# A change to a kernel

A Trainium2 kernel in raw Bass. Each change is traced through the code before it is run; then its result is given, and at the end why.

## The inputs

From the reference program:

~~~python
kernel_name = 'mk_decoder_preln_d1_seqx_r8_393b5d'
~~~

The reference program's inputs, by name, type and shape:

~~~text
x: float32 [16, 128, 256]
ctx_512: float32 [16, 128, 64]
L0_attn_Wq: float32 [256, 2048]
L0_attn_Wk: float32 [256, 512]
L0_attn_Wv: float32 [256, 512]
L0_attn_Wo: float32 [2048, 256]
L0_attn_lam: float32 [16]
L0_xattn_Wq: float32 [2048, 256]
L0_xattn_w_kc_q: float32 [16, 128, 192]
L0_xattn_w_kc_kv: float32 [16, 128, 64]
L0_xattn_W_qr: float32 [16, 192, 64]
L0_xattn_W_kr: float32 [16, 64, 64]
L0_xattn_Wo: float32 [256, 2048]
L0_ffn_gate_w: float32 [16, 256]
L0_ffn_w1: float32 [16, 352, 256]
L0_ffn_w2: float32 [16, 256, 176]
L0_ffn_shared_w1: float32 [704, 256]
L0_ffn_shared_w2: float32 [256, 352]
~~~

## The kernel

This version passes the check below. Parts that the changes do not touch are left out, as marked.

~~~python
import concourse.bass as bass
from concourse import mybir
from contextlib import ExitStack
B, S, DM = 16, 128, 256
KT = DM // 128
CB = 4
NC = B // CB
CW = CB * S
H, HG = 16, 4
NG = H // HG
UN = B
WINDOW = 64
QH = S // 2
SW = HG * S * 3 // 4
# ... lines 15 to 17 left out
XQ, XC = 192, 64
XT = HG * XQ // 128
XP = HG // 2
E, EI, SI, TOPK = 16, 176, 352, 6
# ... lines 22 to 25 left out
RB_QR = RB_KCQ + HG * XQ
# ... lines 27 to 50 left out
def expert_rows(tile):
    at, end = 128 * tile, 128 * tile + 128
    while at < end:
        e = at // EI
        to = min(end, EI * (e + 1))
        yield e, at - 128 * tile, to - 128 * tile
        at = to
def spread_dmas(g):
    return sum(len(list(expert_rows(c_tile(g, t)))) for t in range(SH_N if g == 0 else 0, TG))
def wait(eng, sem, value):
    if isinstance(value, int) and value <= 0:
        return
    eng.wait_ge(sem, value)
def decoder_kernel(nc, x, ctx_in, in_wqk, in_wv, in_wo, in_lam, in_taba, in_rawb, in_tabb, in_kvtab,
# ... lines 65 to 68 left out
    def sem(name):
        return ctx.enter_context(nc.semaphore(name))
    def sb(stack, name, shape, dt=f32):
        return stack.enter_context(nc.sbuf_tensor(name, shape, dt))
    with ctx:
# ... lines 74 to 84 left out
        idb = sb(ctx, "idb", [128, 128], bf16)
        maskf = sb(ctx, "maskf", [128, 128])
        maskb = sb(ctx, "maskb", [128, SW], bf16)
# ... lines 88 to 105 left out
        taba = sb(am, "taba", [128, 6, S])
        ktmp = sb(am, "ktmp", [128, 2, CW])
# ... lines 108 to 112 left out
        qab = sb(am, "qab", [128, 2, 2, HG, CW])
        ea = sb(am, "ea", [128, 2, 2, HG * S])[:, :, :, 0:SW]
        kva = sb(am, "kva", [128, 2, 3, CW])
# ... lines 116 to 168 left out
        ps = ctx.enter_context(nc.psum_tensor("ps", [128, 8, 512], f32))
        def bank(n):
            return ps[:, n, :]
        def quads(ap):
            return ap.rearrange("p (h k) -> p h k", k=S)
# ... lines 174 to 178 left out
        ln_tp, ln_f = sem("ln_transposed"), sem("ln_feature_major")
        ln_h, ln_l, ln_l2 = sem("ln_high"), sem("ln_low_first_tile"), sem("ln_low_second_tile")
        a_raw, a_tab = sem("a_raw_loaded"), sem("a_tables_loaded")
        a_wvl, a_wld = sem("a_wv_loaded"), sem("a_weights_loaded")
# ... lines 183 to 189 stand in the diff
        a_df, a_re, a_dd = sem("a_difference"), sem("a_clipped"), sem("a_denominator")
        a_cb, a_dn = sem("a_norm_ready"), sem("a_weights_normed")
        a_tp, a_pt, a_pv = sem("a_transposed"), sem("a_pt_ready"), sem("a_pv")
        a_woh, a_wol, a_ol = sem("a_wo_high"), sem("a_wo_low"), sem("a_o_low")
# ... lines 194 to 209 left out
        c_z, c_g, c_u = sem("c_gate_constants"), sem("c_gate_done"), sem("c_up_done")
        c_cd, c_cw = sem("c_comb_stored"), [sem("c_comb_spread_even"), sem("c_comb_spread_odd")]
        c_sg, c_hs, c_h = sem("c_silu"), sem("c_silu_comb"), sem("c_hidden_ready")
        c_hr, c_l = sem("c_hidden_high"), sem("c_hidden_low")
# ... lines 214 to 222 stand in the diff
                   ("final", 12, 0): [("prep", 0)], ("final", 12, 1): [("prep", 1)],
                   ("final", 13, 0): [("prep", 2)], ("final", 13, 1): [("prep", 3)], ("final", 13, 2): [("prep", 4)],
                   ("final", 14, 0): [("prep", 5)], ("final", 14, 1): [("ln", 5, 0)], ("final", 14, 2): [("ln", 5, 1)],
# ... lines 226 to 240 left out
        def bcast(tab):
            return tab.unsqueeze(1).broadcast_to([128, CB, S])
# ... lines 243 to 256 left out
        def b_split(ap, h):
            first, at = b_rows(h)
            return [ap[:, first:first + 2, :, at:at + 64],
                    ap[:, 4 + first // 2, :, at:at + 64].rearrange("p k (j a) -> p j k a", j=2)]
# ... lines 261 to 265 left out
        def b_slot(u, s, final=False):
# ... lines 267 to 293 left out
        A_S, B_S = [ps[:, 0:2, :], ps[:, 2:4, :]], ps[:, 0:2, 0:XP * S].rearrange("q i (p k) -> q i p k", k=S)
        def early(ap):
            return ap[..., 0:XP * QH].rearrange("... (p k) -> ... p k", k=QH)
        def late(ap):
            return ap[..., XP * QH:SW].rearrange("... (p k) -> ... p k", k=S)
        def a_blocks(ap):
            return [early(ap)[..., p, :] for p in range(XP)] + [late(ap)[..., p, :] for p in range(XP)]
        def by_head(ap):
            return ap.rearrange("p h (b q) -> p b h q", b=2)
        def by_block(ap):
            return ap.rearrange("p (b h q) -> p b h q", b=2, q=QH)
        PTB, OB, YB, PJ, QRB = 4, 5, 6, 7, 7
        C_G, C_U, C_X = [2, 3], [4, 5], [6, 7]
        def ln_bank(c, kt):
            return 2 * (c % 2) + kt
        def ex_before(g, c, t):
            if c < 0:
                g, c = g - 1, c + NC
            if isinstance(g, int) and g <= 0:
# ... lines 313 to 320 left out
        def _(sp):
            for c in range(NC):
# ... lines 323 to 328 left out
                if c == 1:
                    sp.dma_start(taba[:, :, :], in_taba).then_inc(a_tab, 16)
                    for at in (0, QH):
                        sp.dma_start(maskf[at:at + QH, 0:QH], mask[0:QH, 0:QH]).then_inc(s_mask, 16)
                        sp.dma_start(masku[at:at + QH, :], mask[QH:S, :]).then_inc(s_mask, 16)
                    sp.dma_start(wv[:, :, :], in_wv).then_inc(a_wvl, 16)
            sp.dma_start(nlam[:, :], in_lam).then_inc(a_wld, 16)
            sp.dma_start(wo[:, :, :], in_wo).then_inc(a_wld, 16)
            for g in range(NG):
                if g < NG - 1:
# ... lines 339 to 348 stand in the diff
            sp.wait_ge(a_vf, NG * NC)
            sp.wait_ge(a_pf, NG * NC * AW)
            sp.wait_ge(a_k, NG * NC)
            sp.dma_start(kvin[:, :, :], ctx_in.rearrange("b p d -> p b d")).then_inc(b_ctx, 16)
            sp.dma_start(kvtab[:, :, :], in_kvtab).then_inc(b_ctx, 16)
            for at in (0, 64):
                sp.dma_start(tabb[at:at + 64, 0, :, :], in_tabb[0:64, 0]).then_inc(b_ctx, 16)
                sp.dma_start(tabb[at:at + 32, 1, :, :], in_tabb[96:128, 0]).then_inc(b_ctx, 16)
                sp.dma_start(tabb[at + 32:at + 64, 1, :, :], in_tabb[0:32, 1]).then_inc(b_ctx, 16)
                sp.dma_start(tabb[at:at + 32, 2, :, :], in_tabb[64:96, 0]).then_inc(b_ctx, 16)
                sp.dma_start(tabb[at + 32:at + 64, 2, :, :], in_tabb[32:64, 1]).then_inc(b_ctx, 16)
            sp.wait_ge(s_cst2, 2)
            sp.dma_start(gw[:, :, 0:E], in_gate).then_inc(c_gws, 16)
            def cross(taken):
                sp.wait_ge(b_if, taken + 1)
                for at in range(0, 128, 32):
                    to = at + 32 if at % 64 == 0 else at - 32
                    sp.dma_start(qsw[to:to + 32, :, :], qcs[at:at + 32, 0:2, 1, :]).then_inc(b_sw, 16)
# ... lines 367 to 383 left out
            def store_comb(r):
                sp.wait_ge(c_cc, 1)
                for j in range(CB):
                    at = CW * r + S * j
                    sp.dma_start(comb_d[:, at:at + S], combt[E * j:E * (j + 1), r, :]).then_inc(c_cd, 16)
            def spread(g, c):
# ... lines 390 to 393 left out
                wait(sp, c_hs, 0 if (g, c) == (0, 0) else ex_before(g, c - 1, 0))
# ... lines 395 to 414 left out
        def _(pe):
# ... lines 416 to 448 left out
            def a_project(g_to, c, item, fresh, turns=1):
                if turns > 1:
                    wait(pe, a_pf, item + 1 - turns)
                elif item == AV + 1:
                    pe.wait_ge(a_vf, (g_to * NC + c) + 1)
                elif item == 0 and AV == AN - 1:
                    pe.wait_ge(a_vf, g_to * NC + c)
                else:
                    wait(pe, a_pf, (g_to * NC + c) * AW + a_tile(item))
                to = PJ - (item % turns if turns > 1 else 0)
                if item == AV:
                    for j in range(CB):
                        tok = slice(S * (CB * c + j), S * (CB * c + j + 1))
                        for kt in range(KT):
                            last = pe.matmul(quads(bank(to))[:, j, :], xnf[:, kt, tok],
                                             wv[:, kt, bass.ds(g_to * 128, 128)], start=kt == 0, stop=kt == KT - 1)
                else:
                    if fresh:
                        pe.wait_ge(a_lo, g_to * AW + (a_tile(item) + 1))
                    t = slice(128 * a_tile(item), 128 * a_tile(item) + 128)
                    last = three_pass(bank(to), lambda kt: wah[:, kt, t], lambda kt: wal[:, kt, t], c)
                last.then_inc(a_pj, 1)
            def a_unit(g, u, first=False, final=False, drain=False):
                n, c, j = g * UN + u, u // CB, u % CB
                def slot(s):
                    if not drain and (j, s) in A_SLOT and not (final and c == NC - 1):
# ... lines 475 to 477 left out
                        if first and not ahead and A_SLOT[j, s] == 0:
                            ln_ready(c + 1)
                        a_project(g + 1 if ahead else g, (c + 1) % NC, A_SLOT[j, s], ahead)
                    for what in A_EXTRA.get((a_part(first, final, drain), u, s), []):
# ... lines 482 to 489 left out
                        else:
                            ahead = [i for k, i in A_SLOT.items() if k <= (j, s)]
                            if final and c == NC - 1:
                                ahead = []
                            pe.wait_ge(a_pf, (g * NC + (c + 1)) * AW + len([i for i in ahead if i != AV]))
# ... lines 495 to 504 left out
                    for kt in range(KT):
                        ln_turn(2, kt, OB + kt)
                if not drain:
# ... lines 508 to 527 stand in the diff
                    pe.wait_ge(a_dn, n - 1)
                    wait(pe, a_pt, n - 2)
                    if first and u == 2:
                        pe.wait_ge(ln_h, 2 * 2 + KT)
                    if first and u == 2:
                        pe.wait_ge(a_ptz, 1)
                    for p in range(XP):
                        pe.transpose(quads(bank(PTB))[0:QH, p, :], early(ea[:, u % 2, 0, :])[:, p, :], idf[:, :])
                    for p in range(XP):
                        last = pe.transpose(quads(bank(PTB))[:, XP + p, :], late(ea[:, u % 2, 0, :])[:, p, :], idf[:, :])
                    last.then_inc(a_tp, 1)
                slot(1)
                if two:
                    w = (u - 2) % UN
                    pe.wait_ge(a_pt, n - 1)
                    wait(pe, a_ol, n - 2)
                    pe.matmul(bank(OB), quads(kva[:, (w // CB) % 2, 2, :])[:, w % CB, :],
                              pt[:, u % 2, :, :], start=True, stop=True).then_inc(a_pv, 1)
                if not (first and u < 3):
# ... lines 547 to 549 left out
                    wait(pe, a_y, n - 3)
                    for h in range(HG):
                        for i, (o_, w_) in enumerate(((oah, woh), (oah, wol), (oal, woh))):
                            last = pe.matmul(ps[:, YB, 0:DM], o_[:, (u - 3) % 2, h, :], w_[:, h, :],
                                             start=h == 0 and i == 0, stop=h == HG - 1 and i == 2)
                    last.then_inc(a_wo, 1)
                slot(2)
            def b_prep(g_to, t, bk):
                pe.wait_ge(b_raw_s, g_to * 16 + 16)
                if t < HG:
# ... lines 560 to 564 left out
                for k in range(XT // 2):
                    for h, a, w, row in b_segments(XT // 2 * (t - HG) + k):
                        p, i = h // 2, h % 2
                        at = RB_QR + 2 * p * 2 * XQ + XQ * i + a
                        last = pe.matmul(bk[row:row + w, 128 * k:128 * (k + 1)], raw_b[:, at:at + w],
                                         raw_b[:, RB_KR + 128 * p:RB_KR + 128 * (p + 1)], start=True, stop=True)
                return last
            def b_contract(g_to, c, n, steps):
                q = g_to * NC + c
                pe.wait_ge(b_rp, XT // 2 * q + (1 if steps[0] == 0 else 3))
                if steps[0] == 0:
                    wait(pe, b_if, n - 1)
                    wait(pe, b_qs, q)
# ... lines 578 to 587 left out
            def b_do(g_to, c, what, n):
                kind, t = what
                bk = bank(2 + n_par(n))
                wait(pe, b_if, n - 1)
                if kind == "prep":
                    b_prep(g_to, t, bk).then_inc(b_it, 1)
                    return
                if kind == "qr":
                    b_contract(g_to, c, n, (1, 2)).then_inc(b_it, 1)
                    return
                if kind == "qb":
                    if c == 0:
                        pe.wait_ge(b_if, prep_of(g_to, t) + 1)
# ... lines 601 to 616 left out
            def b_unit(g, u, first=False, final=False, drain=False):
                n, c, j = g * UN + u, u // CB, u % CB
                def slot(s):
# ... lines 620 to 638 left out
                    for what in b_slot(u, s, final):
                        ahead = c == NC - 1 or what[0] == "prep"
                        g_to = g + 1 if ahead and what[0] != "wco" else g
# ... lines 642 to 644 left out
                if not drain:
# ... lines 646 to 648 left out
                    wait(pe, b_ex, n)
                    for p in range(XP):
                        for i in range(2):
                            for q in range(2):
                                d, at = slice(64 * i, 64 * i + 64), S * j + 64 * q
# ... lines 654 to 657 left out
                if two:
                    pe.wait_ge(b_dn, n - 1)
                    wait(pe, b_pt, n - 2)
# ... lines 661 to 664 left out
                if not (first and u < 3):
# ... lines 666 to 668 left out
                    wait(pe, b_y, n - 3)
# ... lines 670 to 674 left out
                if two:
                    w = (u - 2) % UN
                    pe.wait_ge(b_pt, n - 1)
                    wait(pe, b_ol, n - 2)
# ... lines 679 to 687 left out
            def c_gate(g, k, c, t):
# ... lines 689 to 691 left out
                if isinstance(g, int) and g == 0 and t == 0:
                    ln_ready(2 * NC + c)
                wait(pe, c_sg, v - 1)
                three_pass(bank(C_G[k % 2]), lambda kt: wch[:, t, 128 * kt:128 * (kt + 1)],
                           lambda kt: wcl[:, t, 128 * kt:128 * (kt + 1)], c).then_inc(c_g, 1)
            def c_up(g, k, c, t):
                v = g * (NC * TG) + k
                wait(pe, c_h, v - 1)
                three_pass(bank(C_U[k % 2]), lambda kt: wch[:, t, 256 + 128 * kt:384 + 128 * kt],
                           lambda kt: wcl[:, t, 256 + 128 * kt:384 + 128 * kt], c).then_inc(c_u, 1)
            def c_logits():
                pe.wait_ge(c_gws, 16)
                pe.wait_ge(ln_h, 3 * NC * KT)
                for kt in range(KT):
                    for c in range(NC):
                        last = pe.matmul(ps[EQ * c:EQ * (c + 1), C_X[0], :], gw[:, kt, :], xnf[:, kt, CW * c:CW * (c + 1)],
                                         start=kt == 0, stop=kt == KT - 1, skip_group_check=True)
                last.then_inc(c_lg, 1)
            def c_token_major():
                pe.wait_ge(c_lt, 1)
                for j in range(CB):
                    last = pe.transpose(quads(bank(C_X[1]))[:, j, :], glt[:, S * j:S * (j + 1)], idf[:, :])
# ... lines 714 to 721 left out
            for c in range(len(A_START)):
# ... lines 723 to 725 left out
                    ln_ready(0)
                for item in A_START[c]:
                    if item == AV:
# ... lines 729 to 734 stand in the diff
                a_unit(0, u, first=True)
            for g in range(1, NG - 1):
                for u in range(UN):
# ... lines 738 to 760 left out
            def c_down(v, par, g, c, t):
                pe.wait_ge(c_l, v + 1)
                begin, end = c_ends(g, c, t)
                if begin:
                    wait(pe, c_y, c_runs(g, c, t))
                for j in range(CB):
                    for i, (h_, w_) in enumerate(((hhh, wch), (hhh, wcl), (hhl, wch))):
                        last = pe.matmul(ps[:, j // 2, DM * (j % 2):DM * (j % 2 + 1)],
                                         h_[:, par, S * j:S * (j + 1)], w_[:, t, 2 * KT * 128:RC_T],
                                         start=begin and j % 2 == 0 and i == 0, stop=end and i == 2,
                                         skip_group_check=True)
                last.then_inc(c_dn, 1)
            def c_unit(g, k, c, t, before):
                v = g * (NC * TG) + k
                first = isinstance(g, int) and g == 0
# ... lines 776 to 805 left out
        def _(dve):
            def ln_stats(m):
# ... lines 808 to 821 left out
                dve.tensor_scalar(veps[:, CB * c:CB * (c + 1)], mv[:, CB * c:CB * (c + 1), 1], LN_EPS, None,
                                  ALU.add).then_inc(ln_var, 1)
            def ln_norm(m):
                c = m % NC
                dve.wait_ge(ln_rs, m + 1)
                wait(dve, ln_tp, 2 * (m - 2) + 2)
                for j in range(CB):
                    b = CB * c + j
                    last = dve.tensor_scalar(xnt[:, c % 2, j, :], x_sb[:, b, :], mv[:, b, 0:1], rstd[:, b:b + 1],
                                             ALU.subtract, ALU.mult)
                last.then_inc(ln_xt, 1)
            def ln_low(m):
                tok = slice(CW * (m % NC), CW * (m % NC + 1))
# ... lines 835 to 846 left out
            def a_take(g_to, c, item, turns=1):
                chunk = g_to * NC + c
                if item == AV:
                    return
# ... lines 851 to 857 stand in the diff
                                                 taba[at:at + 64, 3, :].unsqueeze(1).broadcast_to([64, CB, S]),
                                                 ALU.mult)
# ... lines 860 to 868 stand in the diff
                if i == 0:
                    dve.wait_ge(b_ctx, 16 * 12)
                    for d in (0, half):
                        dve.tensor_tensor(kvt[:, :, d:d + half], kvin[:, :, half - d:XC - d],
                                          kvtab[:, 1, d:d + half].unsqueeze(1).broadcast_to([128, B, half]),
                                          ALU.mult).then_inc(b_kv, 1)
                elif i == 1:
                    dve.wait_ge(a_pv, NG * UN - CB)
                    dve.tensor_tensor(kvr[:, :, 0, :], kvin[:, :, :],
                                      kvtab[:, 0, :].unsqueeze(1).broadcast_to([128, B, XC]), ALU.mult).then_inc(b_kv, 1)
                else:
                    dve.wait_ge(b_kv, 3)
                    dve.tensor_tensor(kvr[:, :, 0, :], kvr[:, :, 0, :], kvt[:, :, :], ALU.add).then_inc(b_kv, 1)
# ... lines 882 to 886 left out
            def a_ratio(n, par):
                dve.wait_ge(a_r2, n + 1)
                dve.tensor_tensor(ratio[:, par, :], rec2[:, par, :], sums[:, par, 0:4], ALU.mult).then_inc(a_rt, 1)
            def a_rho(n, par, g):
                dve.wait_ge(a_rt, n + 1)
                dve.tensor_tensor(rho[:, par, :], ratio[:, par, :], nlams[:, bass.ds(g * HG, HG)], ALU.mult)\
                   .then_inc(a_rh, 1)
            def a_diff(n, par):
                dve.wait_ge(a_rh, n + 1)
                for h, (e0, e1) in enumerate(zip(a_blocks(ea[:, par, 0, :]), a_blocks(ea[:, par, 1, :]))):
                    last = dve.scalar_tensor_tensor(out=e0, in0=e1, scalar=rho[:, par, h:h + 1], in1=e0,
                                                    op0=ALU.mult, op1=ALU.add)
                last.then_inc(a_df, 1)
            def a_den(n, par):
                dve.wait_ge(a_re, n + 1)
                dve.scalar_tensor_tensor(out=den[:, par, :], in0=sums[:, par, 0:4], scalar=DIFF_EPS,
                                         in1=rsum[:, par, :], op0=ALU.mult, op1=ALU.add).then_inc(a_dd, 1)
# ... lines 904 to 906 left out
            def add_x(b, done, n, added):
                dve.wait_ge(done, n + 1)
                dve.tensor_tensor(x_sb[:, b, :], ps[:, YB, 0:DM], x_sb[:, b, :], ALU.add).then_inc(added, 1)
            def a_unit(g, u, first=False, final=False, drain=False):
# ... lines 911 to 913 left out
                def slot(s):
                    if not drain and (j, s) in A_SLOT and not (final and c == NC - 1):
# ... lines 916 to 932 left out
                if not (first and u < 3) and not (drain and u >= 3):
                    dve.wait_ge(a_o, n - 2)
                    wait(dve, a_wo, n - 4)
# ... lines 936 to 939 left out
                if not drain:
                    dve.wait_ge(a_sc, n + 1)
                    wait(dve, a_ex, n - 1)
# ... lines 943 to 1004 left out
            def b_unit(g, u, first=False, final=False, drain=False):
                n = g * UN + u
                def slot(s):
                    if drain:
                        return
                    for what in b_slot(u, s, final):
                        to = ("qr", (u // CB + 1) % 2) if what[0] == "qr" else what
# ... lines 1012 to 1014 left out
                if not (first and u < 3) and not (drain and u >= 3):
                    dve.wait_ge(b_o, n - 2)
                    wait(dve, b_wo, n - 4)
# ... lines 1018 to 1020 left out
                if not drain:
                    dve.wait_ge(b_sc, n + 1)
                    wait(dve, b_ex, n - 1)
                    dve.tensor_reduce(negmax[:, u % 2, 0:HG].rearrange("q (i p) -> q i p", i=2), B_S, axis=AX.X,
                                      op=ALU.max, negate=True).then_inc(b_mx, 1)
                if not (first and u < 1) and not (drain and u >= 1):
                    par = (u - 1) % 2
                    dve.wait_ge(b_ex, n)
                    wait(dve, b_dn, n - 2)
                    dve.reciprocal(rsum[:, par, :], sums[:, par, 0:HG]).then_inc(b_rs, 1)
# ... lines 1031 to 1065 left out
            def gate_take():
                dve.wait_ge(c_lm, 1)
                src = ps[:, C_X[1], :].rearrange("p (j c e) -> p c j e", j=CB, c=NC)[:, :, :, 0:E]
                step(dve.tensor_copy(gl[:, :, :].rearrange("p (c j) e -> p c j e", j=CB), src))
            def gate(i):
                flat = "p b e -> p (b e)"
                def over_e(ap):
                    return ap.unsqueeze(2).broadcast_to([128, B, E])
                thr = g8[:, :, TOPK - 1:TOPK].broadcast_to([128, B, E])
                if i == 0:
                    step(dve.tensor_reduce(gmx[:, :], gl[:, :, :], axis=AX.X, op=ALU.max, negate=True))
                    step(dve.tensor_tensor(gl[:, :, :], gl[:, :, :], over_e(gmx[:, :]), ALU.add))
                elif i == 1:
                    dve.wait_ge(c_ge, 1)
                    step(dve.tensor_reduce(gsum[:, :], ge[:, :, :], axis=AX.X, op=ALU.add))
                    step(dve.reciprocal(grec[:, :], gsum[:, :]))
                    step(dve.tensor_tensor(gp[:, :, :], ge[:, :, :], over_e(grec[:, :]), ALU.mult))
# ... lines 1083 to 1085 left out
                else:
                    step(dve.tensor_tensor(ggt[:, :, :], gp[:, :, :], thr, ALU.is_gt))
                    step(dve.tensor_tensor(geq[:, :, :], gp[:, :, :], thr, ALU.is_equal))
                    step(dve.tensor_reduce(gn[:, :], ggt[:, :, :], axis=AX.X, op=ALU.add))
                    step(dve.tensor_scalar(glim[:, :], gn[:, :], -1.0, float(TOPK), ALU.mult, ALU.add))
                    step(dve.tensor_tensor_scan(gcum[:, :, :].rearrange(flat), gone[:, :, :].rearrange(flat),
                                                geq[:, :, :].rearrange(flat), 0.0, ALU.mult, ALU.add))
                    step(dve.tensor_tensor(gcum[:, :, :], gcum[:, :, :], over_e(glim[:, :]), ALU.is_le))
                    step(dve.tensor_tensor(gcum[:, :, :], gcum[:, :, :], geq[:, :, :], ALU.mult))
                    step(dve.tensor_tensor(gcum[:, :, :], gcum[:, :, :], ggt[:, :, :], ALU.add))
                    step(dve.tensor_tensor(gp[:, :, :], gp[:, :, :], gcum[:, :, :], ALU.mult))
# ... lines 1097 to 1101 left out
            dve.wait_ge(a_tab, 16)
            ln_norm(1)
            dve.wait_ge(s_const, 16)
            dve.wait_ge(s_mask, 64)
            dve.tensor_copy(idb[:, :], idf[:, :]).then_inc(s_cst, 1)
# ... lines 1107 to 1113 stand in the diff
                a_take(0, 0, item, turns=A_TURNS)
            ln_low(1)
            for item in A_START[1]:
                a_take(0, 0, item, turns=A_TURNS)
            dve.wait_ge(a_pf, AW)
            dve.memset(quads(bank(PTB))[QH:S, 0:XP, :], 0.0).then_inc(a_ptz, 1)
            ln_stats(2)
            dve.wait_ge(a_wld, 32)
            for i in range(2):
                rows = slice(QH * i, QH * i + QH)
                of_head = nlam[rows, :].rearrange("r (g p i) -> r g p i", p=XP, i=2)[:, :, :, i]
                dve.tensor_scalar(nlams[rows, :].rearrange("r (g b p) -> r g b p", b=2, p=XP),
                                  of_head.unsqueeze(2).broadcast_to([QH, NG, 2, XP]), -1.0, None, ALU.mult)\
# ... lines 1127 to 1153 left out
            def c_add(v, c, added):
                dve.wait_ge(c_dn, v + 1)
                for i in range(2):
                    dst = x_sb[:, CB * c + 2 * i:CB * c + 2 * i + 2, :].rearrange("p b d -> p (b d)")
                    last = dve.tensor_tensor(dst, bank(i), dst, ALU.add)
                last.then_inc(c_y, 1)
            def c_unit(g, k, c, t):
# ... lines 1161 to 1166 left out
                dve.tensor_tensor(hh[:, par, :], bank(C_U[par]), sg[:, par, :], ALU.mult).then_inc(c_h, 1)
# ... lines 1168 to 1187 left out
        def _(act):
            def copy(dst, src):
                return act.activation(dst, src, ACT.Copy)
            def ln_take(m, kt, bk):
                tok = slice(CW * (m % NC), CW * (m % NC + 1))
# ... lines 1193 to 1199 left out
            def a_high(g_to, tile):
                act.wait_ge(a_raw, g_to * 16 + 16)
                copy(a_split_tile(wah, tile), a_raw_tile(tile)).then_inc(a_hi, 1)
            def a_take_v(g_to, c, turns=1):
                act.wait_ge(a_pj, (g_to * NC + c) * AN + (AV + 1))
                copy(quads(kva[:, c % 2, 2, :]), quads(bank(PJ - AV % turns))).then_inc(a_vf, 1)
            def exps(n, u, maps, mx, ex, free, dst):
                par = u % 2
                act.wait_ge(mx, n + 1)
                wait(act, free, n - 1)
                for m in range(maps):
                    for h in range(HG):
                        i = m * HG + h
                        src = a_blocks(A_S[par][:, m, :])[h] if maps == 2 else B_S[:, h // XP, h % XP, :]
                        last = act.activation(dst(m, h), src, ACT.Exp, bias=negmax[:, par, i:i + 1],
                                              accum_out=sums[:, par, i:i + 1])
                last.then_inc(ex, 1)
            def a_unit(g, u, first=False, final=False, drain=False):
                n, c, j = g * UN + u, u // CB, u % CB
                def slot(s):
                    item = A_SLOT.get((j, s))
# ... lines 1221 to 1227 left out
                    for what in A_EXTRA.get((a_part(first, final, drain), u, s), []):
                        if what[0] == "ln":
                            ln_take(what[1], what[2], PJ)
                        elif what[0] == "prep":
                            b_take(0, 0, what, what[1], None, bank(PJ))
                        elif what[0] == "kt2":
# ... lines 1234 to 1240 stand in the diff
                        act.wait_ge(a_wld, 32)
                    wait(act, a_wo, n - 3)
                    copy(woh[:, :, :], wo[:, bass.ds(g * HG, HG), :]).then_inc(a_woh, 1)
                slot(0)
                two = not (first and u < 2) and not (drain and u >= 2)
                if two:
                    act.wait_ge(a_tp, n - 1)
                    wait(act, a_pv, n - 3)
                    copy(pt[:, u % 2, :, :], quads(bank(PTB))).then_inc(a_pt, 1)
                if not (first and u < 1) and not (drain and u >= 1):
                    act.wait_ge(a_df, n)
                    par = (u - 1) % 2
                    wait(act, a_dd, n - 2)
# ... lines 1254 to 1259 left out
                if two:
                    act.wait_ge(a_pv, n - 1)
                    wait(act, a_wo, n - 3)
                    copy(by_head(oah[:, (u - 2) % 2, :, :]), by_block(bank(OB))).then_inc(a_o, 1)
                if not drain and not (final and u >= UN - 2):
                    act.wait_ge(a_ex, n + 1)
                    copy(A_S[u % 2][:, :, 0:SW], maskb[:, :].unsqueeze(1).broadcast_to([128, 2, SW])).then_inc(a_mk, 1)
# ... lines 1267 to 1270 left out
            def b_take(g_to, c, what, n, par, bk=None):
# ... lines 1272 to 1275 left out
                elif kind == "prep" and t < HG:
# ... lines 1277 to 1279 left out
                    for high, src in zip(b_split(wbh, t), b_columns(bk)):
                        last = copy(high, src)
# ... lines 1282 to 1285 left out
            def b_unit(g, u, first=False, final=False, drain=False):
# ... lines 1287 to 1301 left out
                if two:
                    act.wait_ge(b_tp, n - 1)
                    wait(act, b_pv, n - 3)
                    copy(pt[:, u % 2, :, :], quads(bank(PTB))).then_inc(b_pt, 1)
# ... lines 1306 to 1308 left out
                if two:
                    act.wait_ge(b_pv, n - 1)
                    wait(act, b_wo, n - 3)
# ... lines 1312 to 1315 left out
            def c_high(g_to, t):
                act.wait_ge(c_raw_s, g_to * 16 + 32)
# ... lines 1318 to 1354 left out
            def c_unit(g, k, c, t, final=False):
# ... lines 1356 to 1358 left out
                wait(act, c_h, v - 1)
                act.activation(sg[:, par, :], bank(C_G[par]), ACT.Silu).then_inc(c_sg, 1)
                act.wait_ge(c_h, v + 1)
                wait(act, c_dn, v - 1)
# ... lines 1363 to 1390 left out
        def _(pool):
            def ln_rstd(m):
                cs = slice(CB * (m % NC), CB * (m % NC + 1))
                pool.wait_ge(ln_var, m + 1)
                pool.tensor_tensor(rstd[:, cs], veps[:, cs], mhalf[:, cs], ALU.pow).then_inc(ln_rs, 1)
            def ln_low(m):
                tok = slice(CW * (m % NC), CW * (m % NC + 1))
# ... lines 1398 to 1404 left out
                    ln_low(m)
            def a_low(g_to, tile):
                pool.wait_ge(a_hi, g_to * AW + (tile + 1))
                pool.tensor_tensor(a_split_tile(wal, tile), a_raw_tile(tile), a_split_tile(wah, tile).bitcast(f32),
# ... lines 1409 to 1415 stand in the diff
                    last = pool.tensor_tensor(part, part, rden[:, par, XP * i:XP * (i + 1)].unsqueeze(2)
                                              .broadcast_to([128, XP, (QH, S)[i]]), ALU.mult)
                last.then_inc(a_dn, 1)
            def norm(n, par, ready, done, src, rec):
                pool.wait_ge(ready, n + 1)
                pool.tensor_tensor(src[:, par, :, :], src[:, par, :, :],
                                   rec[:, par, :].unsqueeze(2).broadcast_to([128, HG, S]), ALU.mult).then_inc(done, 1)
            def a_unit(g, u, first=False, final=False, drain=False):
# ... lines 1424 to 1435 left out
                    ln_rstd(5)
                if final and u == 15:
                    ln_low(5)
                if drain and u == 0:
# ... lines 1440 to 1451 stand in the diff
                        if item != AV:
                            a_low(g + 1, a_tile(item))
            def c_low(g_to, t):
                pool.wait_ge(c_hi, g_to * TG + (t + 1))
# ... lines 1456 to 1462 left out
            a_low(0, 1)
            ln_rstd(1)
            ln_low(0)
            for tile in range(2, AW):
# ... lines 1467 to 1472 stand in the diff
                a_unit(0, u, first=True)
            with pool.Fori(1, NG - 1) as g:
                for u in range(UN):
                    a_unit(g, u)
            for u in range(UN):
                a_unit(NG - 1, u, final=True)
            def rope(g_to, c, j, item):
                pool.wait_ge(b_if, item + 1)
                f, s = b_at(2 * j), b_at(2 * j + 1)
                pool.tensor_tensor(qcs[:, f, 0, :], qcs[:, f, 0, :], qcs[:, s, 1, :], ALU.add)
                pool.tensor_tensor(qcs[:, s, 0, :], qcs[:, s, 0, :], qcs[:, f, 1, :], ALU.add).then_inc(b_rp, 1)
            def tails(g_to, c):
                pool.wait_ge(b_sw, 64 * (g_to * NC + (c + 1)))
                pool.tensor_tensor(qcs[:, 0:2, 0, :], qcs[:, 0:2, 0, :], qsw[:, :, :], ALU.add).then_inc(b_rp, 1)
# ... lines 1487 to 1536 left out
            def c_scale(g, c, t):
# ... lines 1538 to 1542 left out
                pool.tensor_tensor(sg[:, par, :], sg[:, par, :], cw[:, c % 2, t, :], ALU.mult).then_inc(c_hs, 1)
# ... lines 1544 to 1557 left out
def _tables(np):
    f = np.float32
    pos = np.arange(S, dtype=f)
    def table(dim, rep):
        inv = (f(1.0) / np.power(f(10000.0), np.arange(0, dim, 2, dtype=f) / f(dim))).astype(f)
        ang = (pos[:, None] * inv[None, :]).astype(f).astype(np.float64)
        cos, sin = np.cos(ang), np.sin(ang)
        if rep:
            return np.repeat(cos, 2, axis=1), np.repeat(sin, 2, axis=1)
# ... lines 1567 to 1573 stand in the diff
    b_tab = np.stack([np.tile(cq, (2, 1)).reshape(3, 128, S), np.tile(sq, (2, 1)).reshape(3, 128, S)])
    b_tab = b_tab.transpose(2, 1, 0, 3)
    ck, sk = table(XC, True)
    sk = np.concatenate([-sk[:, :XC // 2], sk[:, XC // 2:]], axis=1)
    kv = np.stack([ck, sk], axis=1)
    q, k = np.arange(S)[:, None], np.arange(S)[None, :]
    mask = np.where((k <= q) & (k >= q - WINDOW + 1), 0.0, NEG)
    sel = np.zeros((CG + 1, 128, TG, 128))
    for g in range(CG + 1):
        for t in range(TG):
            for i in range(128):
                e = ((g % CG) * TG + t) * 128 + i
                rows = [e // EI + E * m for m in range(3)] if e < E * EI else [3 * E]
                sel[g, rows, t, i] = 1.0
    to = lambda a: np.ascontiguousarray(a.astype(f))
    return to(a_tab), to(b_tab), to(kv), to(mask), to(np.eye(128)), sel.astype(f)
def kernel(**inputs):
    import numpy as np
    import concourse.bacc as _bacc
    from concourse.bass_utils import run_bass_kernel_spmd as _run
    w = {k: np.asarray(v) for k, v in inputs.items()}
    a_tab, b_tab, kvtab, mask, ident, sel = _tables(np)
    f = np.float32
    def rows(a):
        return a.reshape(KT, 128, -1).transpose(1, 0, 2)
    def again(a):
        return np.concatenate([a, a[:1]], axis=0)
    wq, wk, wv = w["L0_attn_Wq"], w["L0_attn_Wk"], w["L0_attn_Wv"]
    a_wqk = []
    for g in range(NG):
        k = wk[:, 128 * g:128 * (g + 1)]
        a_wqk.append(rows(np.concatenate([k[:, :64], k[:, :64], k[:, 64:], k[:, 64:],
                                          wq[:, 512 * g:512 * (g + 1)]], axis=1)))
    a_wv = rows(wv)
    a_wo = w["L0_attn_Wo"].reshape(H, 128, DM).transpose(1, 0, 2)
    a_lam = np.broadcast_to(w["L0_attn_lam"][None, :], (128, H))
# ... lines 1610 to 1613 left out
    b_raw = np.zeros((NG, 128, RB_N), f)
    for g in range(NG):
        for i in range(HG):
# ... lines 1617 to 1653 left out
~~~

## The check

Each version is built for the chip and then run in the instruction-level simulator with its race detector on. The run must end, and the outputs must be finite and agree with the reference within bounds. A version can fail by a data race, a semaphore race, a deadlock, NaN or inf, wrong values, a read of memory that it has not written, or a refusal by the build. The simulator fills memory that was never written with NaN and refuses most reads of bytes that still belong to an earlier tile. The race detector takes semaphore waits and drains, with what follows from them, as order. Queue order serves between TensorE's matmuls and transposes, except in the row-tile case below; on another engine it does not order a compute instruction's write after an earlier compute instruction's read, whatever the distance. It also counts as data races, when nothing orders them, two engines on one PSUM bank and 32-partition quadrant, reads included; two matmuls from different row tiles of one tiling mode into one bank and quadrant; and two Pool instructions in which different Q7 cores both read or both write the same 16 partitions, the cores being counted from each operand's start partition. A wait on an engine's compute instruction covers its earlier compute instructions. Most reads of SBUF or PSUM bytes last written under another tensor's name are refused, padding included.

## Change 1, to the kernel above

~~~diff
--- before.py
+++ after.py
@@ -183,7 +183,8 @@
         a_hi, a_lo = sem("a_w_high"), sem("a_w_low")
         a_vf = sem("a_values_taken")
         a_pj, a_pf, a_k = sem("a_projected"), sem("a_projection_taken"), sem("a_k_ready")
-        a_kd, a_tn = sem("a_k_copied"), sem("a_table_negated")
+        a_qx = [sem(f"a_q_sines_crossed{h}") for h in range(HG)]
+        a_qr, a_tn = sem("a_q_rotated"), sem("a_table_negated")
         a_sc, a_mx, a_ex = sem("a_scores"), sem("a_negmax"), sem("a_exp")
         a_mk = sem("a_mask_in_place")
         a_r2, a_rt, a_rh = sem("a_rec2"), sem("a_ratio"), sem("a_rho")
@@ -214,9 +215,9 @@
         c_dn, c_y = sem("c_down_done"), sem("c_x_added")
         s_out, s_cst2, c_gws = sem("out_stored"), sem("mhalf_ready"), sem("c_gate_weights_loaded")
         block = ctx.enter_context(nc.Block())
-        A_ITEMS = ["k", "q0", "q1", "q2", "v", "q3"]
+        A_ITEMS = ["k", "q0", "q1", "q2", "q3", "v"]
         AN, AV = len(A_ITEMS), A_ITEMS.index("v")
-        A_SLOT = {(0, 1): 0, (1, 0): 1, (1, 1): 2, (2, 1): 3, (3, 0): 4, (3, 1): 5}
+        A_SLOT = {(0, 0): 0, (0, 1): 1, (1, 0): 2, (1, 1): 3, (2, 0): 4, (3, 0): 5}
         AW = AN - 1
         A_EXTRA = {("first", 3, 0): [("ln", 3, 0)], ("first", 7, 0): [("ln", 3, 1)],
                    ("final", 11, 0): [("ln", 4, 0)], ("final", 11, 1): [("ln", 4, 1)],
@@ -339,10 +340,11 @@
                     sp.wait_ge(a_lo, g * AW + AW)
                     sp.dma_start(raw_a[:, :, :], in_wqk[g + 1]).then_inc(a_raw, 16)
                 for c in range(NC):
-                    sp.wait_ge(a_k, g * NC + c + 1)
-                    for m in range(2):
-                        for at in (0, 64):
-                            sp.dma_start(kva[at:at + 64, c % 2, m, :], ktmp[64 * m:64 * m + 64, 0, :]).then_inc(a_kd, 16)
+                    for h in range(HG if g or c else 0):
+                        sp.wait_ge(a_pf, (g * NC + c) * AW + (h + 2))
+                        for to, at in ((64, 0), (0, 64)):
+                            sp.dma_start(qab[to:to + 64, 1 - c % 2, 1, h, :], qab[at:at + 64, c % 2, 1, h, :])\
+                              .then_inc(a_qx[h], 16)
             sp.wait_ge(a_woh, NG)
             sp.wait_ge(a_wol, NG)
             sp.dma_start(raw_b[:, :], in_rawb[0]).then_inc(b_raw_s, 16)
@@ -508,20 +510,21 @@
                     if j == 0:
                         pe.wait_ge(a_pf, (g * NC + (c + 1)) * AW)
                         pe.wait_ge(a_vf, g * NC + (c + 1))
-                        pe.wait_ge(a_kd, 64 * (g * NC + (c + 1)))
+                        pe.wait_ge(a_k, g * NC + (c + 1))
+                        pe.wait_ge(a_qr, HG * (g * NC + (c + 1)))
                     wait(pe, a_mk, n - 1)
                     tok = slice(S * j, S * (j + 1))
-                    for m in range(2):
-                        sc = A_S[u % 2][:, m, 0:SW]
-                        if first and u < 2:
-                            pe.matmul(sc, idb[:, :], maskb[:, :], start=True, stop=False, skip_group_check=True)
-                        for at, to, keys in ((QH, late(sc), S), (0, early(sc), QH)):
-                            for h in range(HG):
-                                rows = slice(QH * (h % 2), QH * (h % 2) + QH)
-                                last = pe.matmul(to[rows, h // 2, :],
-                                                 qab[:, c % 2, m, h, S * j + at:S * j + at + QH],
-                                                 kva[:, c % 2, m, S * j:S * j + keys],
-                                                 start=False, stop=at == 0, skip_group_check=True)
+                    if first and u < 2:
+                        for m in range(2):
+                            pe.matmul(A_S[u % 2][:, m, 0:SW], idb[:, :], maskb[:, :], start=True, stop=False,
+                                      skip_group_check=True)
+                    for at, part, keys in ((QH, late, S), (0, early, QH)):
+                        for m, h in ((0, 0), (1, 1), (0, 1), (1, 0), (0, 2), (1, 3), (0, 3), (1, 2)):
+                            rows, d = slice(QH * (h % 2), QH * (h % 2) + QH), slice(64 * m, 64 * m + 64)
+                            last = pe.matmul(part(A_S[u % 2][:, m, 0:SW])[rows, h // 2, :],
+                                             qab[d, c % 2, 0, h, S * j + at:S * j + at + QH],
+                                             kva[d, c % 2, 0, S * j:S * j + keys],
+                                             start=False, stop=at == 0, skip_group_check=True)
                     last.then_inc(a_sc, 1)
                 two = not (first and u < 2) and not (drain and u >= 2)
                 if two:
@@ -729,6 +732,7 @@
                         pe.wait_ge(a_wvl, 16)
                     a_project(0, 0, item, True, A_TURNS)
             pe.wait_ge(a_vf, 1)
+            pe.wait_ge(a_pf, AW)
             pe.wait_ge(s_cst, 3)
             pe.wait_ge(a_wld, 32)
             for u in range(UN):
@@ -851,7 +855,7 @@
                 dve.wait_ge(a_pj, chunk * AN + (item + 1))
                 src, par = quads(bank(PJ - (item % turns if turns > 1 else 0))), c % 2
                 if item == 0:
-                    wait(dve, a_kd, 64 * chunk)
+                    wait(dve, a_k, chunk)
                     dve.tensor_tensor(quads(ktmp[:, 0, :]), src, bcast(taba[:, 4, :]), ALU.mult)
                     for to_, at in ((64, 0), (0, 64)):
                         last = dve.tensor_tensor(quads(ktmp[to_:to_ + 64, 1, :]), src[at:at + 64],
@@ -860,9 +864,14 @@
                     last.then_inc(a_pf, 1)
                     return
                 h = a_tile(item) - 1
-                to = ((qab[:, par, 0, h, :], 0), (qab[:, par, 1, h, :], 1))
-                for dst, tab in to:
-                    last = dve.tensor_tensor(quads(dst), src, bcast(taba[:, tab, :]), ALU.mult)
+                dve.tensor_tensor(quads(qab[:, par, 0, h, :]), src, bcast(taba[:, 0, :]), ALU.mult)
+                if turns == 1:
+                    last = dve.tensor_tensor(quads(qab[:, par, 1, h, :]), src, bcast(taba[:, 1, :]), ALU.mult)
+                else:
+                    for to_, at in ((64, 0), (0, 64)):
+                        last = dve.tensor_tensor(quads(qab[to_:to_ + 64, 1 - par, 1, h, :]), src[at:at + 64],
+                                                 taba[at:at + 64, 1, :].unsqueeze(1).broadcast_to([64, CB, S]),
+                                                 ALU.mult)
                 last.then_inc(a_pf, 1)
             def kv_step(i):
                 half = XC // 2
@@ -1107,7 +1116,7 @@
             dve.tensor_copy(early(maskb[:, :]), maskf[:, 0:QH].unsqueeze(1).broadcast_to([128, XP, QH]))\
                .then_inc(s_cst, 1)
             dve.tensor_copy(late(maskb[:, :]), masku.unsqueeze(1).broadcast_to([128, XP, S])).then_inc(s_cst, 1)
-            dve.tensor_scalar(taba[64:128, 0, :], taba[64:128, 0, :], -1.0, None, ALU.mult).then_inc(a_tn, 1)
+            dve.tensor_scalar(taba[64:128, 1, :], taba[64:128, 1, :], -1.0, None, ALU.mult).then_inc(a_tn, 1)
             dve.tensor_scalar(taba[:, 3, :], taba[:, 3, :], -1.0, None, ALU.mult).then_inc(a_tn, 1)
             dve.wait_ge(a_tn, 2)
             for item in A_START[0]:
@@ -1234,7 +1243,7 @@
                             r = what[1]
                             act.wait_ge(b_kvp, r + 1)
                             if r == 0:
-                                act.wait_ge(a_sc, NG * UN - CB)
+                                act.wait_ge(a_sc, NG * UN - CB + 1)
                             copy(kt2[:, CB * r:CB * (r + 1), :], quads(bank(PJ))).then_inc(b_kvc, 1)
                 if u == 3 and not drain:
                     if first:
@@ -1409,7 +1418,16 @@
                                    ALU.subtract).then_inc(a_lo, 1)
             def a_keys(g_to, c):
                 pool.wait_ge(a_pf, (g_to * NC + c) * AW + 1)
-                pool.tensor_tensor(ktmp[:, 0, :], ktmp[:, 0, :], ktmp[:, 1, :], ALU.add).then_inc(a_k, 1)
+                pool.tensor_tensor(kva[:, c % 2, 0, :], ktmp[:, 0, :], ktmp[:, 1, :], ALU.add).then_inc(a_k, 1)
+            def a_queries(g_to, c, heads):
+                for h in heads:
+                    if isinstance(g_to, int) and g_to == 0 and c == 0:
+                        pool.wait_ge(a_pf, h + 2)
+                    else:
+                        pool.wait_ge(a_qx[h], 32 * (g_to * NC + c))
+                    q = qab[:, c % 2, 0, h, :]
+                    pool.tensor_tensor(q, q, qab[:, 1 - c % 2, 1, h, :], ALU.add).then_inc(a_qr, 1)
+            A_TURNED = [(), (0,), (1, 2), (3,)]
             def a_norm(n, par):
                 pool.wait_ge(a_cb, n + 1)
                 for i, part in enumerate((early(ea[:, par, 0, :]), late(ea[:, par, 0, :]))):
@@ -1440,12 +1458,13 @@
                     ln_rstd(6)
                 if drain:
                     return
-                if final and c >= NC - 2:
-                    if u == UN - 2 * CB:
-                        a_keys(g, NC - 1)
+                if final and c == NC - 1:
                     return
                 if j == 0:
                     a_keys(g + 1 if c == NC - 1 else g, (c + 1) % NC)
+                a_queries(g + 1 if c == NC - 1 else g, (c + 1) % NC, A_TURNED[j])
+                if final:
+                    return
                 if 0 < u - CB * (NC - 2) <= CB:
                     for s in range(2):
                         item = A_SLOT.get(((u - 1) % CB, s), AV)
@@ -1467,6 +1486,7 @@
                 a_low(0, tile)
             a_keys(0, 0)
             ln_low(1)
+            a_queries(0, 0, range(HG))
             ln_rstd(2)
             ln_rstd(3)
             for u in range(UN):
@@ -1567,7 +1587,7 @@
         return cos, sin
     c, s = (t.T for t in table(128, False))
     cc = lambda a, b: np.concatenate([a, b], axis=0)
-    a_tab = np.stack([cc(c, s) / 8, cc(s, c) / 8, cc(c, -c), cc(-s, s), cc(c, c), cc(s, s)], axis=1)
+    a_tab = np.stack([cc(c, c) / 8, cc(s, s) / 8, cc(c, -c), cc(-s, s), cc(c, c), cc(s, s)], axis=1)
     cq, sq = (t.T for t in table(XQ, True))
     half = XQ // 2
     sq = np.concatenate([sq[half:], -sq[:half]], axis=0)
~~~

### Trace

1. Hunks in order.
 - Semaphores: `a_kd` goes; `a_qx[0..3]` and `a_qr` come, a net of four more.
 - `A_ITEMS`: v moves last, so AN=6, AV=5, AW=5. `A_SLOT` puts k at (0,0), q0 (0,1), q1 (1,0), q2 (1,1), q3 (2,0), v (3,0).
 - SP: the copies ktmp to kva go; per-head crossings from `qab[at, c%2, 1, h]` to `qab[to, 1-c%2, 1, h]` come.
 - PE scores: K=64 operands at partitions 64m, into banks A_S[u%2], map m; new waits on `a_k` and `a_qr`; prologue wait `a_pf, AW`.
 - DVE: cosine product to qab[par,0,h], sine product to qab[par,1,h], or crossed to qab[1-par,1,h] in the prologue; table 1 negated instead of table 0.
 - ACT: the kt2 wait goes from 60 to 61.
 - Pool: `a_keys` writes kva[c%2,0]; new `a_queries`; new final returns; tables 0 and 1.

2. Arithmetic. Table 0 is (c,c)/8 and table 1 is (s,s)/8, negated on 64:128 to (s,-s)/8. Crossed, rows 0:64 receive -q2·s and rows 64:128 receive q1·s. The sum is (q1c-q2s, q2c+q1s). The old map 0 used q*(c,-s) against k1 twice, the same dot product; old map 1 used q*(s,c), also the same. `ktmp` holds cos*k in slot 0 and crossed sines in slot 1, and its sum already served both 64-row halves. The values agree.

3. Are the row tiles safe in PSUM? m=0 reads partitions 0:64 and writes the first bank of A_S[par]; m=1 reads 64:128 and writes the second bank. No bank receives both row tiles, for either `late` or `early`. The idb mask matmul is a full 128-row matmul, another tiling mode, so queue order serves. Its start flags are given once per bank before both maps' adds. Both operands start at 0 or 64, which is legal.

4. Semaphore counts. On `a_pf`, chunk q adds 5: k, q0 to q3. SP waits 5q+h+2, which is exactly head h taken. `a_qx[h]` gains 32 per chunk q≥1. Pool waits 32q: q=1 gives 32; chunk (1,0), q=4, gives 128 from chunks 1 to 4; q=15 gives 480. Each is the full total issued so far. Chunk 0 waits `a_pf` h+2 instead. `a_qr` is 4 per chunk and PE waits 4(q+1).

5. Can the sine product of chunk q+1 overwrite crossed data of chunk q? Both sit in qab[par(q+1),1,h]. Pool reads the crossed data and raises `a_qr`. PE waits for 4(q+1) at j==0 before the scores. The q0 projection of q+1 is in slot(1), printed after the scores, and DVE waits for its `a_pj`. The chain DMA, a_qx, Pool, a_qr, PE, a_pj, DVE closes it.

6. Can the crossing of q+1 overwrite its destination qab[par(q),1,h] early? Its last use is as the DMA source of chunk q, complete before Pool passed `a_qx[h]` at 32q, hence before step 5's chain and the `a_pf` that SP awaits. In the prologue chunk 0 is crossed by DVE into qab[1,1], Pool reads it, and chunk 1's DVE write waits for PE's `a_qr` of 4. This requires A_TURNS above 1; its line is left out.

7. qab[par,0,h]: chunk q+1 overwrites chunk q-1. PE's projection stands after every score of q-1 on PE, and a wait on it covers the earlier ones. For kva[c%2,0], Pool waits for `a_pf` of k of chunk q+1, projected after the last score of q-1. ktmp is protected by `wait(dve, a_k, chunk)`. V stays in slot (3,0), where it was.

8. Bank PJ. For item 0, `elif item == 0 and AV == AN - 1` waits for `a_vf`≥q, the previous v. v waits for all five takes. At first u=3, ln(3,0) uses PJ after v; k comes next at u=4 slot 0, waiting on `a_vf`. Is the ln copy ordered? ACT does it in slot(0) of u=3, before its copy to `pt` that raises `a_pt` to 2, and PE awaits `a_pt, n - 1` = 2 in u=3. That covers it. In the prologue `a_vf 1` does not imply q3, and the added `pe.wait_ge(a_pf, AW)` covers that.

9. New weights: Pool's `a_low` runs at u=9 (tiles 0,1), u=10 (2,3) and u=11 (4), before PE asks for g+1's tile 0 at u=12. SP at g=1 waits `a_lo` 10, met by u=11, before Pool at u=13 needs the crossings of chunk (1,0). No cycle.

10. Pool waits: at j=1 it needs q0 from PE's j=0 slot 1; at j=2, q1 and q2 from PE's j=1; at j=3, q3 from PE's j=2 slot 0. PE's unit j needs only `a_dn` n-1, an older norm. That leaves no ring. In the prologue `a_queries(0,0)` stands before `ln_rstd(2)`; DVE takes all chunk 0 items before `ln_stats(2)`, so nothing circles.

11. k has moved to slot(0) of j=0, so `ln_ready(2)` and `ln_ready(3)` are met half a unit earlier, at u=4 and u=8. If the low halves of chunk 3 were computed in unit 8 behind DVE's slot(0), a ring would form. The placing lines, within 943 to 1004 and 1424 to 1435, are left out. Chunk 3's last transpose is in u=7 slot 0, which leaves room. This remains open.

12. The tail. Final returns: c=2 still does `a_keys(3,3)` at u=8 and queries at u=9 to 11; c=3 returns. kt2 now waits for `a_sc` 61, the first score of chunk 3, which implies every `a_qr`, so parity 0 is free of crossed data. kvr waits for `a_pv` 60, issued after that score as well. The placement of wbh is left out.

13. Operands: Pool's adds are SBUF only, all start at partition 0, and in place is exact overlap, so cores stay on their own partitions. DVE's crossed writes have equal input starts, one in PSUM. The DMAs move 64 contiguous rows with increments of 16. Four more semaphores are few; the total cannot be formed.

14. Weighing: no printed line shows a fault. The riskiest new access is DVE's sine product over the crossed half, closed by `pe.wait_ge(a_qr, HG * (g * NC + (c + 1)))` ahead of slot(1). The residual risk is the earlier k slot against unseen layer-norm placement (a hang), then an unseen alias. The forecast is a pass.

Verdict before the run: it passes the check (chance of passing: 68 in 100).

### Result

The version passed the check.

## Why change 1 passed

A near version failed with a semaphore race:

~~~text
SemaphoreRace: SP (I-72) increments semaphore 128:a_q_sines_crossed from 32 to 48 and is not ordered after Pool (I-13949)'s wait for it >= 32, which can be met by SP (I-69) (incremented it to 16), SP (I-70) (incremented it to 32) and also by SP (I-70) (incremented it to 32) and this update: on hardware the wait may pass after either.
~~~

From that version to this one:

~~~diff
--- before.py
+++ after.py
@@ -184,5 +184,6 @@
         a_vf = sem("a_values_taken")
         a_pj, a_pf, a_k = sem("a_projected"), sem("a_projection_taken"), sem("a_k_ready")
-        a_qx, a_qr, a_tn = sem("a_q_sines_crossed"), sem("a_q_rotated"), sem("a_table_negated")
+        a_qx = [sem(f"a_q_sines_crossed{h}") for h in range(HG)]
+        a_qr, a_tn = sem("a_q_rotated"), sem("a_table_negated")
         a_sc, a_mx, a_ex = sem("a_scores"), sem("a_negmax"), sem("a_exp")
         a_mk = sem("a_mask_in_place")
@@ -344,5 +345,5 @@
                         for to, at in ((64, 0), (0, 64)):
                             sp.dma_start(qab[to:to + 64, 1 - c % 2, 1, h, :], qab[at:at + 64, c % 2, 1, h, :])\
-                              .then_inc(a_qx, 16)
+                              .then_inc(a_qx[h], 16)
             sp.wait_ge(a_woh, NG)
             sp.wait_ge(a_wol, NG)
@@ -1424,5 +1425,5 @@
                         pool.wait_ge(a_pf, h + 2)
                     else:
-                        pool.wait_ge(a_qx, 32 * (g_to * (NC * HG) + (HG * c + h + 1 - HG)))
+                        pool.wait_ge(a_qx[h], 32 * (g_to * NC + c))
                     q = qab[:, c % 2, 0, h, :]
                     pool.tensor_tensor(q, q, qab[:, 1 - c % 2, 1, h, :], ALU.add).then_inc(a_qr, 1)
~~~

The riskiest place is the wait on the crossing DMAs. The near version raised one `a_qx` for all heads. Pool's head 0 wait in chunk 1 was `32 * (4 + 0 + 1 - 4)` = 32. SP issues head 1's crossing once `a_pf` shows that head taken, and nothing makes it await Pool's head 0 wait or the completion of head 0's copies. The message shows this: I-69 and I-70 give 16 and 32, and I-72, likely head 1's first copy, gives 48. The message states the rule: different increments may meet the wait. The Trainium skill's DMA page gives the hardware reason: DMAs in flight sharing a semaphore can fill each other's counts.

Now `.then_inc(a_qx[h], 16)` leaves two copies per head and chunk, and `pool.wait_ge(a_qx[h], 32 * (g_to * NC + c))` wants the full total. The next increments of that head come a chunk later and are ordered. Pool passes the wait and raises `a_qr`. PE takes `pe.wait_ge(a_qr, HG * (g * NC + (c + 1)))` before the scores and projects q0 of the next chunk in slot 1, later heads after it. DVE takes each and raises `a_pf`, which SP awaits before reissuing. The same chain guards the reused `qab` halves.

The trace in hindsight. The forecast was right. Steps 4 to 6 decided it: full totals per head, and the chain from Pool through `a_qr`, PE and DVE to SP. That chain also orders the next increments after Pool's wait, but the trace applied it to the data only and never asked about a semaphore race.

Step 10 is false in "PE's unit j needs only `a_dn` n-1, an older norm": at j == 0 PE also waits for `a_k` q+1 and `a_qr` 4(q+1), the last raised by Pool in the unit before.

Step 6 assumed A_TURNS above 1, step 11 left the layer-norm placement open, and step 12 left wbh's placement open. The pass settles these for the simulator: no hang and no reported alias.

To carry over. When per-head DMAs signal a consumer that waits head by head, check that every later increment of the same semaphore is ordered after that wait or after the increments that it counts; then find the chain of waits that orders the next round's increments.
